# A change to a kernel

A Trainium2 kernel in raw Bass. Each change is traced through the code before it is run; then its result is given, and at the end why.

## The inputs

From the reference program:

~~~python
kernel_name = 'mk_prb_d1_jaxref_r8_7be27f'
_drawn_inputs = setup_inputs
def setup_inputs(seed: int=0):
    np.random.seed(seed)
    _w = jnp.asarray
    def _L0_attn_setup():
        import jax, jax.numpy as jnp
        import numpy as np
        N, L, D_IN, H, HD, D_OUT = (4, 256, 128, 16, 64, 128)
        DIM = H * HD
        key = jax.random.key(seed)
        ks = jax.random.split(key, 5)
        s_in = 1.0 / np.sqrt(D_IN)
        s_d = 1.0 / np.sqrt(DIM)
        return {'data': jax.random.normal(ks[0], (N, L, D_IN), jnp.float32), 'W_qkv': jax.random.uniform(ks[1], (D_IN, 3 * DIM), jnp.float32, -s_in, s_in), 'b_qkv': jax.random.uniform(ks[2], (3 * DIM,), jnp.float32, -s_in, s_in), 'W_out': jax.random.uniform(ks[3], (DIM, D_OUT), jnp.float32, -s_d, s_d), 'b_out': jax.random.uniform(ks[4], (D_OUT,), jnp.float32, -s_d, s_d)}
    _L0_attn_in = _L0_attn_setup()
    def _L0_ffn_setup():
        import jax, jax.numpy as jnp
        import numpy as np
        from jax import lax
        T, B, I, M, O = (32, 64, 128, 128, 128)
        def _xavier(key, shape):
            fan_out, fan_in = shape
            limit = float(np.sqrt(6.0 / (fan_in + fan_out)))
            return jax.random.uniform(key, shape, jnp.float32, -limit, limit)
        key = jax.random.key(seed)
        ks = jax.random.split(key, 9)
        x = jax.random.normal(ks[0], (T, B, I), jnp.float32)
        return {'x': x, 'wf': _xavier(ks[1], (M, I)), 'uf': _xavier(ks[2], (M, M)), 'bf': jnp.zeros((M,), jnp.float32), 'wi': _xavier(ks[3], (M, I)), 'ui': _xavier(ks[4], (M, M)), 'bi': jnp.zeros((M,), jnp.float32), 'wc': _xavier(ks[5], (M, I)), 'uc': _xavier(ks[6], (M, M)), 'bc': jnp.zeros((M,), jnp.float32), 'wo': _xavier(ks[7], (O, I)), 'uo': _xavier(ks[8], (O, M)), 'bo': jnp.zeros((O,), jnp.float32), 'in_c': jnp.zeros((M,), jnp.float32)}
    _L0_ffn_in = _L0_ffn_setup()
    _d = {'L0_attn_data': _L0_attn_in['data'], 'L0_attn_W_qkv': _L0_attn_in['W_qkv'], 'L0_attn_b_qkv': _L0_attn_in['b_qkv'], 'L0_attn_W_out': _L0_attn_in['W_out'], 'L0_attn_b_out': _L0_attn_in['b_out'], 'L0_ffn_wf': _L0_ffn_in['wf'], 'L0_ffn_uf': _L0_ffn_in['uf'], 'L0_ffn_bf': _L0_ffn_in['bf'], 'L0_ffn_wi': _L0_ffn_in['wi'], 'L0_ffn_ui': _L0_ffn_in['ui'], 'L0_ffn_bi': _L0_ffn_in['bi'], 'L0_ffn_wc': _L0_ffn_in['wc'], 'L0_ffn_uc': _L0_ffn_in['uc'], 'L0_ffn_bc': _L0_ffn_in['bc'], 'L0_ffn_wo': _L0_ffn_in['wo'], 'L0_ffn_uo': _L0_ffn_in['uo'], 'L0_ffn_bo': _L0_ffn_in['bo'], 'L0_ffn_in_c': _L0_ffn_in['in_c']}
    _x0 = _d['L0_attn_data']
    _d['L0_attn_data'] = jax.random.normal(jax.random.fold_in(jax.random.key(seed), 1), (8, 512, 128), dtype=_x0.dtype)
    del _x0
    return _d
def setup_inputs(seed=0):
    import zlib
    import numpy as np
    out = dict(_drawn_inputs(seed))
    spreads = {'L0_ffn_bf': (0.0, 0.736),
     'L0_ffn_bi': (0.0, 0.698),
     'L0_ffn_bc': (0.0, 0.1),
     'L0_ffn_bo': (0.0, 0.1),
     'L0_ffn_in_c': (0.0, 0.8)}
    factors = {'L0_attn_W_qkv': 3.775, 'L0_attn_b_out': 3.666}
    for name, (base, spread) in spreads.items():
        noise = np.random.default_rng([zlib.crc32(name.encode()), seed]).standard_normal(out[name].shape)
        drawn = base * np.exp(spread * noise) if base else spread * noise
        out[name] = jnp.asarray(drawn.astype(out[name].dtype))
    for name, factor in factors.items():
        out[name] = (out[name] * factor).astype(out[name].dtype)
    return out
~~~

## The kernel

This version passes the check below. Parts that the changes do not touch are left out, as marked.

~~~python
import concourse.bass as bass
from concourse import mybir
from contextlib import ExitStack
def build_block(nc, data, W_qkv, b_qkv, W_out, b_out, wf, uf, bf, wi, ui, bi, wc, uc, bc, wo, uo, bo, in_c, out):
    f32 = mybir.dt.float32
    f32r = mybir.dt.float32r
    ALU = mybir.AluOpType
    ACT = mybir.ActivationFunctionType
    AX = mybir.AxisListType
    P = 128
    N, L, D = data.shape
    DIM = W_qkv.shape[1] // 3
    PAIRS = DIM // P
    HD = P // 2
    TB = L // P
# ... lines 16 to 23 left out
    data_t = data.rearrange("n (b p) d -> p n b d", p=P)
# ... lines 25 to 29 left out
    with ctx:
        def sb(name, shape, dt=f32):
            return ctx.enter_context(nc.sbuf_tensor(name, shape, dt))
        def sem(name):
            return ctx.enter_context(nc.semaphore(name))
        ident = sb("ident", [P, P])
        ones = sb("ones", [P, HD])
        bcol = sb("bcol", [P, 32])
# ... lines 38 to 48 stand in the diff
        QH = sb("QH", [P, 4, L], f32r)
        QL = sb("QL", [P, 4, L], f32r)
        KH = sb("KH", [P, 4, L], f32r)
        KL = sb("KL", [P, 4, L], f32r)
        MROW = sb("MROW", [P, 2, 2, L], f32r)
        ONEROW = sb("ONEROW", [P, P], f32r)
        PSUMK = sb("PSUMK", [P, 2, 2, L])
        R16 = sb("R16", [P, L // 32])
        RD = sb("RD", [P, 2, L])
# ... lines 58 to 69 stand in the diff
        gwL = sb("gwL", [P, 8, P], f32r)
        DH = sb("DH", [P, L], f32r)
        DL = sb("DL", [P, L], f32r)
# ... lines 73 to 75 left out
        spare = sb("spare", [P, 2])
        stats = sb("stats", [P, N, TB, 6])
# ... lines 78 to 86 stand in the diff
        gw_half = [probs[:, 1, 1, k, :].rearrange("p (w m) -> p w m", m=P) for k in range(2)]
        turned = TG[:, :]
        resid = RES[:, :, :].rearrange("p b (a c) -> p (b a) c", c=32)
        early = state[:, :].rearrange("p (a c) -> p a c", c=32)
        st = ctx.enter_context(nc.psum_tensor("st", [P, 2, 2, L], f32))
        mx = ctx.enter_context(nc.psum_tensor("mx", [P, 2, L], f32))
        pv = ctx.enter_context(nc.psum_tensor("pv", [P, L], f32))
        misc = ctx.enter_context(nc.psum_tensor("misc", [P, L], f32))
        first_v = [pv[:, :], misc[:, :], pv[:, :], misc[:, :]]
        first_q = [st[:, 0, 0, :], st[:, 1, 0, :], pv[:, :], st[:, 0, 0, :]]
        first_k = [st[:, 0, 1, :], st[:, 1, 1, :], misc[:, :], st[:, 0, 1, :]]
        folded = st[:, 0, 0, 0:1]
        q_banks, k_banks = [st[:, 0, 0, :], st[:, 1, 0, :]], [st[:, 0, 1, :], st[:, 1, 1, :]]
        value_banks = [pv[:, :], misc[:, :]]
        GATES = (1, 0, 2)
        gate_banks = [misc[:, :], mx[:, 0, :], mx[:, 1, :]]
        def x_bank(n):
            return pv[:, :] if n else mx[:, 0, :]
        w_banks = [pv[:, :], misc[:, :]]
        passed_sp = sem("passed_sp")
        ld_x0 = sem("ld_x0")
        ld_b, ld_w, ld_wo = sem("ld_b"), sem("ld_w"), sem("ld_wo")
        ld_x = [sem("ld_x12"), sem("ld_x34"), sem("ld_x57")]
        ld_W = [sem("ld_Wq"), sem("ld_Wk"), sem("ld_Wv")]
        id0, id1, ones_set, pads_set, pads_nm, eps_set = sem("id0"), sem("id1"), sem("ones_set"), sem("pads_set"), sem("pads_nm"), sem("eps_set")
        bias_tr, bias_col, bias_half, bias_fold, bias_fin = (sem("bias_tr"), sem("bias_col"), sem("bias_half"),
                                                             sem("bias_fold"), sem("bias_fin"))
        gw_tr, gw_raw, gw_hi, gw_lo = sem("gw_tr"), sem("gw_raw"), sem("gw_hi"), sem("gw_lo")
        bn_part, bn_done, std_done, rstd_done, xn_done, xt_done, xh_done, xl_done = (
            sem("bn_part"), sem("bn_done"), sem("std_done"), sem("rstd_done"), sem("xn_done"), sem("xt_done"),
            sem("xh_done"), sem("xl_done"))
        wh_done, wl_done = sem("wh_done"), [sem("wl_q"), sem("wl_k"), sem("wl_v")]
        v_half, p_half = sem("v_half"), sem("p_half")
        state_done, state_hi, state_lo, gate_done, t_done, ab_done, h_done, ht_done = (
            sem("state_done"), sem("state_hi"), sem("state_lo"), sem("gate_done"), sem("t_done"), sem("ab_done"),
            sem("h_done"), sem("ht_done"))
        q_done, k_done, v_done, den_done, o_done, tr_done = (
            sem("q_done"), sem("k_done"), sem("v_done"), sem("den_done"), sem("o_done"), sem("tr_done"))
        st_done, mx_done, pv_done = sem("st_done"), sem("mx_done"), sem("pv_done")
        v_evac, q_hi, k_hi, exp_done, pv_evac, o_evac = (
            sem("v_evac"), sem("q_hi"), sem("k_hi"), sem("exp_done"),
            sem("pv_evac"), sem("o_evac"))
        q_lo, k_lo, red_done, tt_done, den_used, r16_done, rd_done, out_done = (
            sem("q_lo"), sem("k_lo"), sem("red_done"), sem("tt_done"), sem("den_used"), sem("r16_done"),
            sem("rd_done"), sem("out_done"))
# ... lines 132 to 137 stand in the diff
        def wait(eng, s, value):
            if not (isinstance(value, int) and value <= 0):
# ... lines 140 to 147 stand in the diff
            return STRETCHES * n + j if isinstance(n, int) and n < 2 else N
        def batches(eng, step):
            step(0, True, False)
            step(1, False, False)
# ... lines 152 to 175 stand in the diff
                for a in range(2):
                    for to, of, count in ((0, 0, 32), (32, 0, 64), (96, 32, 32)):
                        sp.dma_start(RX[to:to + count, a, :],
                                     R4[HD * a + of:HD * a + of + count, :]).then_inc(d_r, 16)
            def place_max(t, s):
                sp.wait_ge(tt_done, t + 1)
                wait(sp, st_done, 4 * t - 8 - 4 * (s % 2))
                sp.sem_inc(passed_sp, 1)
                to = MROW[0:HD + 1:HD, s // 2 % 2, s % 2, :].bitcast(f32).rearrange("p (b g i) -> p b g i", b=TB, g=4)
# ... lines 185 to 198 stand in the diff
                    if not (last and j == 3):
                        place_max(8 * n + 2 * j + 2, 2 * j + 2)
                    if last and j == 0:
                        for g in range(4):
                            sp.dma_start(early[32 * g:32 * g + 32, :, :], out_g[0, g, :, :, :]).then_inc(early_in, 16)
                    if last and j == 1:
                        sp.wait_ge(early_done, 1)
                        for g in range(4):
                            sp.dma_start(out_g[0, g, :, :, :], early[32 * g:32 * g + 32, :, :]).then_inc(early_out, 16)
                    if j == 1 and not last:
                        sp.wait_ge(v_done, 8 * n + 8)
# ... lines 210 to 216 stand in the diff
                        sp.wait_ge(out_done, n)
                        sp.sem_inc(passed_sp, 1)
                        for g in range(4):
                            sp.dma_start(out_g[n - 1, g, :, :, :], resid[32 * g:32 * g + 32, :, :]).then_inc(out_rows, 16)
                    if j == 3 and not first:
                        sp.wait_ge(out_rows, 64 * n)
                        sp.sem_inc(passed_sp, 1)
            batches(sp, step)
            sp.dma_start(RES[:, :, :], data_t[:, N - 1, :, :]).then_inc(d_res, 16)
            sp.wait_ge(out_done, N)
            sp.dma_start(out_t[:, N - 1, :, :], RES[:, :, :]).then_inc(out_rows, 16)
            sp.wait_ge(out_rows, 64 * (N - 1) + 16)
            sp.wait_ge(early_out, 64)
        @block.gpsimd
        def _(pool):
            nc.gpsimd.memset(ident[:, :], 0.0).then_inc(id0, 1)
# ... lines 233 to 244 left out
            def lo_weights(i):
                pool.wait_ge(wh_done, i + 1)
                nc.gpsimd.tensor_tensor(WL[:, i * DIM:(i + 1) * DIM], W_raw[:, i * DIM:(i + 1) * DIM],
# ... lines 248 to 255 stand in the diff
                pool.wait_ge(gw_hi, k + 1)
                nc.gpsimd.tensor_tensor(gwL[:, 4 * k:4 * k + 4, :], gw_half[k], gwH[:, 4 * k:4 * k + 4, :],
                                        ALU.subtract).then_inc(gw_lo, 1)
            lo_weights(0)
            lo_weights(2)
# ... lines 261 to 275 stand in the diff
                e = probs[:, s % 2, :, :, :]
                nc.gpsimd.tensor_tensor(PSUMK[:, s % 2, :, :], e[:, :, 0, :], e[:, :, 1, :], ALU.add).then_inc(sum_part, 1)
# ... lines 278 to 287 left out
            def step(n, first, last):
                for j in range(STRETCHES):
                    s, t = 2 * j, 8 * n + 2 * j
                    for k in range(2):
                        first_sum(n, j, t + k, s + k)
                        second_sum(t + k, s + k)
                        third_sum(t + k, s + k)
                        due = STANDARDISED.get((cell_step(n, j), k))
# ... lines 296 to 305 stand in the diff
            act.dma_start(brow[0:3 * PAIRS, :], b_qkv.rearrange("(c r) -> c r", r=P)).then_inc(ld_b, 16)
            for i, v in enumerate((b_out, bf, bi, bc, bo, in_c)):
# ... lines 308 to 310 left out
            def deviation(n0, n1):
                act.wait_ge(bn_done, TB * n1)
# ... lines 313 to 319 stand in the diff
            def tanh_gate(r, k):
                g = GATES[k]
                act.wait_ge(gate_done, 3 * r + k + 1)
                if g == 2:
                    act.wait_ge(state_done, r + 1)
                nc.scalar.activation(tg[:, :] if g == 2 else gate_banks[k], gate_banks[k], ACT.Tanh,
                                     bias=bcol[:, B_C:B_C + 1] if g == 2 else bhalf[:, g:g + 1],
                                     scale=1.0 if g == 2 else 0.5).then_inc(t_done, 1)
            def hi_state(r):
                act.wait_ge(state_done, r + 1)
                nc.scalar.copy(DH[:, :], state[:, :]).then_inc(state_hi, 1)
            def tanh_h(count, out=OT):
                act.wait_ge(h_done, count)
                nc.scalar.activation(out[:, :], misc[:, :], ACT.Tanh, bias=bcol[:, B_O:B_O + 1]).then_inc(ht_done, 1)
            def hi_q(t, s, source):
                act.wait_ge(q_done, t + 1)
                wait(act, st_done, 4 * t - 12)
                nc.scalar.activation(QH[:, s % 4, :], source, ACT.Identity,
                                     bias=bcol[:, s % PAIRS:s % PAIRS + 1]).then_inc(q_hi, 1)
            def hi_k(t, s, source):
                act.wait_ge(k_done, t + 1)
                wait(act, st_done, 4 * t - 12)
                nc.scalar.activation(KH[:, s % 4, :], source, ACT.Identity,
                                     bias=bcol[:, PAIRS + s % PAIRS:PAIRS + s % PAIRS + 1]).then_inc(k_hi, 1)
# ... lines 344 to 360 stand in the diff
                    wait(act, pv_done, t - 1)
                    wait(act, sum_done, t - 1)
                nc.scalar.activation(probs[:, s % 2, :, u, :], st[:, u % 2, :, :], ACT.Exp,
                                     scale=SCALE).then_inc(exp_done, 1)
            def hi_gates(k):
# ... lines 366 to 368 left out
                nc.scalar.mul(gwH[:, 4 * k:4 * k + 4, :], w_banks[k].rearrange("p (w m) -> p w m", m=P),
# ... lines 370 to 374 left out
            nc.scalar.copy(bcol[:, 0:BIASES], misc[:, 0:BIASES]).then_inc(bias_col, 1)
# ... lines 376 to 390 left out
            def evac_values(t, j):
                for k in range(2):
                    evac_v(6 + t, 1 if j < 2 else 0, 2 * (j % 2) + k, value_banks[k])
            def step(n, first, last):
                for j in range(STRETCHES):
# ... lines 396 to 402 stand in the diff
                    if first and j == 0:
                        hi_k(2, 2, first_k[2])
                    for u in range(1, TB):
                        exps(t, s, u)
                    if first and j == 0:
# ... lines 408 to 411 left out
                    for u in range(TB):
# ... lines 413 to 425 left out
                    if j == 1 and not first and r == N:
                        tanh_h(n if last else n - 1)
                    if last and j == 0:
                        tanh_h(N - 2, tg)
# ... lines 430 to 436 stand in the diff
        @block.vector
# ... lines 438 to 444 stand in the diff
                for b in range(TB):
                    dve.wait_ge(bn_part, TB * n + b + 1)
                    nc.vector.bn_aggr(mv[:, n, b, :], stats[:, n, b, :]).then_inc(bn_done, 1)
# ... lines 448 to 454 left out
            def invert(k, n0, n1):
                dve.wait_ge(std_done, k + 1)
                nc.vector.reciprocal(rstd[:, n0:n1, :], std[:, n0:n1, :]).then_inc(rstd_done, 1)
# ... lines 458 to 464 stand in the diff
                nc.vector.tensor_tensor(WL[:, i * DIM:(i + 1) * DIM], W_raw[:, i * DIM:(i + 1) * DIM],
# ... lines 466 to 472 stand in the diff
            def forget(r):
                dve.wait_ge(t_done, 3 * r + 2)
                dve.wait_ge(state_done, r + 1)
                nc.vector.scalar_tensor_tensor(mx[:, 0, :], mx[:, 0, :], 1.0, state[:, :], ALU.add, ALU.mult).then_inc(ab_done, 1)
            def admit(r):
                dve.wait_ge(t_done, 3 * r + 3)
                nc.vector.scalar_tensor_tensor(tg[:, :], misc[:, :], 1.0, tg[:, :], ALU.add, ALU.mult).then_inc(ab_done, 1)
            def update(r):
                dve.wait_ge(ab_done, 2 * r + 2)
                nc.vector.scalar_tensor_tensor(state[:, :], mx[:, 0, :], 0.5, tg[:, :], ALU.mult, ALU.add).then_inc(state_done, 1)
            def lo_k(t, s, source):
                dve.wait_ge(k_hi, t + 1)
                nc.vector.scalar_tensor_tensor(KL[:, s % 4, :], source,
                                               bcol[:, PAIRS + s % PAIRS:PAIRS + s % PAIRS + 1],
                                               KH[:, s % 4, :], ALU.add, ALU.subtract).then_inc(k_lo, 1)
            def lo_q(t, s, source):
                dve.wait_ge(q_hi, t + 1)
                nc.vector.scalar_tensor_tensor(QL[:, s % 4, :], source, bcol[:, s % PAIRS:s % PAIRS + 1],
                                               QH[:, s % 4, :], ALU.add, ALU.subtract).then_inc(q_lo, 1)
            def maxima(t, s, b):
                if b == 0:
                    wait(dve, tt_done, t - 1)
                dve.wait_ge(mx_done, 4 * t + b + 1)
                nc.vector.tensor_reduce(NM[:, s % 2, 0:2 * TB].rearrange("p (h b) -> p h b", h=2)[:, :, b],
                                        mx[:, :, :], AX.X, ALU.max, negate=True).then_inc(red_done, 1)
            def turn_max(n, t, s):
                dve.wait_ge(red_done, 4 * t + 4)
                wait(dve, d_m[s % 2], placed(n, s) - 64)
                nc.vector.transpose(TT[:, s % 2, :], NM[:, s % 2, :]).then_inc(tt_done, 1)
            def divisors(t, s, source, count):
                r = RD[:, s % 2, :]
                dve.wait_ge(den_done, count)
                wait(dve, norm_done, t - 1)
                nc.vector.transpose(r, source).then_inc(den_used, 1)
# ... lines 507 to 509 left out
                nc.vector.transpose(r.rearrange("p (c j) -> p c j", j=32),
                                    R16[:, :].unsqueeze(2).to_broadcast([P, L // 32, 32])).then_inc(rd_done, 1)
# ... lines 512 to 516 left out
            def fill_divisors(n, j, t, a):
                dve.wait_ge(d_r, 96 * (fours(n, j) - 1))
# ... lines 519 to 532 stand in the diff
                    nc.vector.scalar_tensor_tensor(OT[:, :], (mx[:, 0, :] if last else mx[:, 1, :]), bfin[:, :], OT[:, :], ALU.add,
# ... lines 534 to 539 stand in the diff
                dve.wait_ge(d_res, 64 * n + 64)
                nc.vector.tensor_tensor(resid, turned.rearrange("p (j c) -> p j c", c=32), resid, ALU.add).then_inc(out_done, 1)
# ... lines 542 to 553 left out
            nc.vector.tensor_scalar(bhalf[:, :], bcol[:, B_F:B_F + 2], 0.5, None, ALU.mult).then_inc(bias_half, 1)
            nc.vector.tensor_scalar(state[:, :], bcol[:, IN_C:IN_C + 1].to_broadcast([P, L]), 2.0, None,
                                    ALU.mult).then_inc(state_done, 1)
# ... lines 557 to 579 left out
            def step(n, first, last):
                for j in range(STRETCHES):
# ... lines 582 to 628 left out
                    if j == 2 and not first:
                        finish(n - 1)
                    if last and j == 0:
# ... lines 632 to 638 stand in the diff
                        invert_four(n, j)
                    if first and j == 1:
                        invert(2, 3, N)
# ... lines 642 to 648 stand in the diff
            nc.vector.tensor_tensor(RES[:, :, :], misc[:, :].rearrange("p (b d) -> p b d", d=D), RES[:, :, :],
                                    ALU.add).then_inc(out_done, 1)
        @block.tensor
        def _(pe):
            def product(dst, terms):
                for i, (stationary, moving) in enumerate(terms):
                    last = nc.tensor.matmul(dst, stationary, moving, start=(i == 0), stop=(i == len(terms) - 1))
                return last
            pe.wait_ge(id1, 1)
# ... lines 658 to 668 stand in the diff
                        pe.wait_ge(state_lo, at + 1)
                    last = nc.tensor.matmul(dst[:, :], stationary, moving, start=(i == 0), stop=(i == 5))
                last.then_inc(done, 1)
# ... lines 672 to 679 stand in the diff
                    for h in range(2):
                        dst, terms = groups[h ^ swap]
                        stationary, moving = terms[i]
                        last = nc.tensor.matmul(dst, stationary[OWN[h], :], moving[OWN[h], :], start=(slot == 0),
# ... lines 684 to 686 left out
                        if slot == 5:
                            last.then_inc(done[h ^ swap], 1)
            def project_pair(s, k, t, slots):
                groups = []
                for column, dst in ((0, q_banks[k]), (DIM, k_banks[k])):
# ... lines 692 to 698 left out
            def project_values(t, j, slots, staged):
# ... lines 700 to 705 left out
                if 0 in slots:
                    wait(pe, pv_evac, t)
                    if j == 2:
                        pe.wait_ge(d_xs, staged)
# ... lines 710 to 712 left out
            def project_v(half, tb, hi=XSH, lo=XSL, dst=misc):
                c = slice(2 * DIM + half * L, 2 * DIM + (half + 1) * L)
                b = slice(tb * P, (tb + 1) * P)
                product(dst[:, :], [(hi[:, b], WH[:, c]), (lo[:, b], WH[:, c]),
                                    (hi[:, b], WL[:, c])]).then_inc(v_done, 1)
            def score_maxima(t, s, b):
# ... lines 719 to 721 left out
                wait(pe, red_done, 4 * t + b)
# ... lines 723 to 726 left out
            def scores(n, t, s, u, parts=range(4)):
                b = slice(u * P, (u + 1) * P)
                terms = ((KH, QH), (KH, QL), (KL, QH))
                if 0 in parts:
                    wait(pe, exp_done, 4 * t + u - 1)
# ... lines 732 to 752 left out
            def sums(t, s, dst):
                pe.wait_ge(sum_done, t + 1)
                for h in range(2):
                    last = nc.tensor.matmul(dst[OWN[h], :], ones[:, :], PSUMK[:, s % 2, h, :], start=True, stop=True)
                last.then_inc(den_done, 1)
            def four_sums(t):
# ... lines 759 to 762 left out
                        last = nc.tensor.matmul(st[g:g + 32, 1, 1, :], ones[:, 0:32], PSUMK[:, a, h, :], start=True,
                                                stop=True, tile_position=(0, g))
# ... lines 765 to 771 stand in the diff
                pe.wait_ge(o_evac, n + 1)
                for b in range(TB):
                    last = nc.tensor.transpose(misc[:, b * P:(b + 1) * P], OT[:, b * P:(b + 1) * P], ident[:, :])
                last.then_inc(tr_done, 1)
            def turn_gates(k):
                pe.wait_ge(ld_w, 16 * 8)
                for i in range(4):
                    last = nc.tensor.transpose(w_banks[k][:, i * P:(i + 1) * P], w_raw[:, 4 * k + i, :], ident[:, :])
                last.then_inc(gw_tr, 1)
            def fold(pairs):
                for c in pairs:
                    last = nc.tensor.matmul(folded, WO[:, c, :], bcol[:, B_V + c:B_V + c + 1], start=(c == 0),
# ... lines 784 to 788 left out
            nc.tensor.transpose(misc[:, 0:BIASES], brow[0:BIASES, :], ident[0:BIASES, 0:BIASES]).then_inc(bias_tr, 1)
            pe.wait_ge(xl_done, 1)
# ... lines 791 to 802 left out
            pe.wait_ge(ld_wo, 16)
# ... lines 804 to 806 left out
            for tb in range(2, TB):
                pe.wait_ge(v_evac, tb - 1)
                project_v(0, tb, XH[:, 0, :], XL[:, 0, :], first_v[tb])
            score_maxima(0, 0, 3)
            for k in range(2):
                pe.wait_ge(v_evac, 3 + k)
                turn_gates(k)
            fold((2, 3, 4))
# ... lines 815 to 826 stand in the diff
                    ahead = not (last and j >= 2)
                    coming = not (last and j == 3)
                    if first and j == 0:
# ... lines 830 to 868 left out
                    elif coming:
                        if not first and j == 2:
                            pe.wait_ge(o_evac, n)
                        pe.wait_ge(state_done, r + 1)
# ... lines 873 to 879 left out
                    else:
                        staged = 32 * n + 64
                        wait(pe, four_turned, fours(n, j) - 1)
# ... lines 883 to 917 left out
                    elif ahead:
# ... lines 919 to 925 left out
                        score_maxima(t + 3, s + 3, 3)
# ... lines 927 to 957 stand in the diff
                        pe.wait_ge(pv_evac, t)
                    if r + 1 < N:
                        pe.wait_ge(xl_done, r + 2)
                    pe.wait_ge(exp_done, 4 * t + 4)
                    pe.wait_ge(v_evac, 8 * n + (4 if j < 2 else 8))
# ... lines 963 to 974 left out
                    elif j == 1:
# ... lines 976 to 983 left out
                    else:
                        sums(t + 1, s + 1, st[:, 0, 0, :])
# ... lines 986 to 994 stand in the diff
        'L0_ffn_uo', 'L0_ffn_bo', 'L0_ffn_in_c']
# ... lines 996 to 1011 left out
~~~

## The check

Each version is built for the chip and then run in the instruction-level simulator with its race detector on. The run must end, and the outputs must be finite and agree with the reference within bounds. A version can fail by a data race, a semaphore race, a deadlock, NaN or inf, wrong values, a read of memory that it has not written, or a refusal by the build. The simulator fills memory that was never written with NaN and refuses most reads of bytes that still belong to an earlier tile. The race detector takes semaphore waits and drains, with what follows from them, as order. Queue order serves between TensorE's matmuls and transposes, except in the row-tile case below; on another engine it does not order a compute instruction's write after an earlier compute instruction's read, whatever the distance. It also counts as data races, when nothing orders them, two engines on one PSUM bank and 32-partition quadrant, reads included; two matmuls from different row tiles of one tiling mode into one bank and quadrant; and two Pool instructions in which different Q7 cores both read or both write the same 16 partitions, the cores being counted from each operand's start partition. A wait on an engine's compute instruction covers its earlier compute instructions. Most reads of SBUF or PSUM bytes last written under another tensor's name are refused, padding included.

## Change 1, to the kernel above

~~~diff
--- before.py
+++ after.py
@@ -38,11 +38,13 @@
         bhalf = sb("bhalf", [P, 2])
         bfin = sb("bfin", [P, 1])
         probs = sb("probs", [P, 2, 2, TB, L])
-        XH = sb("XH", [P, N, L], f32r)
-        XL = sb("XL", [P, N, L], f32r)
+        XH = sb("XH", [P, 2, L], f32r)
+        XL = sb("XL", [P, 2, L], f32r)
         WH = sb("WH", [P, 3 * DIM], f32r)
         WL = sb("WL", [P, 3 * DIM], f32r)
         WO = sb("WO", [P, PAIRS, D])
+        WOH = sb("WOH", [P, PAIRS, D], f32r)
+        WOL = sb("WOL", [P, PAIRS, D], f32r)
         VALL = sb("VALL", [P, TB, DIM])
         XSH = sb("XSH", [P, L], f32r)
         XSL = sb("XSL", [P, L], f32r)
@@ -58,12 +60,13 @@
         SD = sb("SD", [P, L])
         R4 = sb("R4", [P, L // 32])
         RX = sb("RX", [P, 2, L // 32])
-        PV2 = sb("PV2", [P, 2, L])
-        AT = sb("AT", [P, PAIRS, L])
+        U = sb("U", [P, 4, L])
+        AH = sb("AH", [P, PAIRS, L], f32r)
+        AL = sb("AL", [P, PAIRS, L], f32r)
         OT = sb("OT", [P, L])
         TG = sb("TG", [P, L])
         RES = sb("RES", [P, TB, D])
-        XR = sb("XR", [P, N - 3, TB, D])
+        XN = sb("XN", [P, 3, TB, D])
         state = sb("state", [P, L])
         tg = sb("tg", [P, L])
         gwH = sb("gwH", [P, 8, P], f32r)
@@ -78,9 +81,15 @@
         std = sb("std", [P, N, TB])
         mv = sb("mv", [P, N, TB, 2])
         rstd = sb("rstd", [P, N, TB])
-        x_at = AT[:, 0:3, :].rearrange("p n (b d) -> p n b d", d=D)
+        def blocks_of(tile):
+            return tile.rearrange("p (b d) -> p b d", d=D)
+        x_later = [blocks_of(OT[:, :]), blocks_of(TG[:, :])]
         def x_raw(n):
-            return x_at[:, n, :, :] if n < 3 else XR[:, n - 3, :, :]
+            if n < 3:
+                return XN[:, n, :, :]
+            return (blocks_of(OT[:, :]), blocks_of(TG[:, :]), RES[:, :, :], blocks_of(U[:, 2, :]),
+                    blocks_of(U[:, 3, :]))[n - 3]
+        x_store = nc.dram_tensor("x_store", [N, 2, P, L], f32, kind="Internal").ap()
         W_raw = probs[:, 0, :, :, :].rearrange("p a b l -> p (a b l)")[:, 0:3 * DIM]
         w_raw = probs[:, 1, 0, 0:2, :].rearrange("p b (w i) -> p (b w) i", w=4)
         brow = probs[0:32, 1, 0, 2, 0:P]
@@ -132,6 +141,9 @@
         sum_part, sum_done, norm_done, last_norm = sem("sum_part"), sem("sum_done"), sem("norm_done"), sem("last_norm")
         d_m, d_r = [sem("d_m_even"), sem("d_m_odd")], sem("d_r")
         out_turned = sem("out_turned")
+        wo_hi, wo_lo, ah_done, al_done = sem("wo_hi"), sem("wo_lo"), sem("ah_done"), sem("al_done")
+        ld_again = [sem("ld_again6"), sem("ld_again7")]
+        d_store, d_last, d_first = [sem("d_store_even"), sem("d_store_odd")], sem("d_last"), sem("d_first")
         early_in, early_turned, early_done, early_out = sem("early_in"), sem("early_turned"), sem("early_done"), sem("early_out")
         four_done, four_turned, four_inverted = sem("four_done"), sem("four_turned"), sem("four_inverted")
         d_xs, d_res, out_rows = sem("d_xs"), sem("d_res"), sem("out_rows")
@@ -140,8 +152,8 @@
                 eng.wait_ge(s, value)
         def fours(n, j):
             return STRETCHES * n + j + 1
-        def unnormalised(s):
-            return AT[:, s % PAIRS, :] if s % PAIRS >= 2 else PV2[:, s % PAIRS, :]
+        def joined(s):
+            return U[:, s % 4, :]
         def placed(n, s):
             return (STRETCHES * n + s // 2 + 1) * 64
         def cell_step(n, j):
@@ -152,24 +164,30 @@
             with eng.Fori(2, N - 1) as n:
                 step(n, False, False)
             step(N - 1, False, True)
-        STANDARDISED = {(0, 0): 2, (2, 0): 3, (2, 1): 4, (3, 0): 5, (4, 0): 6, (5, 0): 7}
+        STANDARDISED = {(0, 0): 2, (2, 0): 3, (2, 1): 4, (3, 0): 5, (3, 1): 6, (4, 0): 7}
         block = ctx.enter_context(nc.Block())
         @block.sync
         def _(sp):
-            sp.dma_start(x_raw(0), data_t[:, 0, :, :]).then_inc(ld_x0, 16)
+            sp.dma_start(XN[:, 0, :, :], data_t[:, 0, :, :]).then_inc(ld_x0, 16)
             for i in range(2):
                 sp.dma_start(W_raw[:, i * DIM:(i + 1) * DIM], W_qkv[:, i * DIM:(i + 1) * DIM]).then_inc(ld_W[i], 16)
-            sp.dma_start(x_at[:, 1:3, :, :], data_t[:, 1:3, :, :]).then_inc(ld_x[0], 16)
+            sp.dma_start(XN[:, 1:3, :, :], data_t[:, 1:3, :, :]).then_inc(ld_x[0], 16)
             sp.dma_start(W_raw[:, 2 * DIM:3 * DIM], W_qkv[:, 2 * DIM:3 * DIM]).then_inc(ld_W[2], 16)
             for i, w in enumerate((wf, wi, wc, wo, uf, ui, uc, uo)):
                 sp.dma_start(w_raw[:, i, :], w).then_inc(ld_w, 16)
             sp.dma_start(WO[:, :, :], Wo_v).then_inc(ld_wo, 16)
-            sp.dma_start(XR[:, 0:2, :, :], data_t[:, 3:5, :, :]).then_inc(ld_x[1], 16)
-            sp.dma_start(XR[:, 2:N - 3, :, :], data_t[:, 5:N, :, :]).then_inc(ld_x[2], 16)
-            def stage_x(n):
-                sp.wait_ge(xl_done, n + 1 if isinstance(n, int) else N)
-                sp.dma_start(XSH[:, :].bitcast(f32), XH[:, n, :].bitcast(f32)).then_inc(d_xs, 16)
-                sp.dma_start(XSL[:, :].bitcast(f32), XL[:, n, :].bitcast(f32)).then_inc(d_xs, 16)
+            for n in range(3, N):
+                sp.dma_start(x_raw(n), data_t[:, n, :, :]).then_inc(ld_x[1 if n < 5 else 2], 16)
+            def store_x(n):
+                sp.wait_ge(xl_done, n + 1)
+                sp.dma_start(x_store[n, 0, :, :], XH[:, n % 2, :].bitcast(f32)).then_inc(d_store[n % 2], 16)
+                sp.dma_start(x_store[n, 1, :, :], XL[:, n % 2, :].bitcast(f32)).then_inc(d_store[n % 2], 16)
+            def load_x(n, hi, lo, landed):
+                for i in range(2):
+                    if not isinstance(n, int) or n % 2 == i:
+                        sp.wait_ge(d_store[i], 32 * (n // 2 + 1) if isinstance(n, int) else 32 * (N // 2))
+                sp.dma_start(hi.bitcast(f32), x_store[n, 0, :, :]).then_inc(landed, 16)
+                sp.dma_start(lo.bitcast(f32), x_store[n, 1, :, :]).then_inc(landed, 16)
             def spread_divisors(n, j):
                 sp.wait_ge(four_inverted, fours(n, j) - 1)
                 sp.sem_inc(passed_sp, 1)
@@ -185,14 +203,30 @@
                 for g in range(4):
                     of = 32 * g
                     sp.dma_start(to[:, :, g, :], TT[of:of + 2 * TB, s % 2, :]).then_inc(d_m[s % 2], 16)
-            stage_x(0)
+            sp.wait_ge(xl_done, 1)
+            sp.dma_start(XSH[:, :].bitcast(f32), XH[:, 0, :].bitcast(f32)).then_inc(d_xs, 16)
+            sp.dma_start(XSL[:, :].bitcast(f32), XL[:, 0, :].bitcast(f32)).then_inc(d_xs, 16)
+            store_x(0)
             sp.wait_ge(pads_set, 4)
             place_max(0, 0)
             place_max(1, 1)
             def step(n, first, last):
                 for j in range(STRETCHES):
+                    if cell_step(n, j) == 3:
+                        for i in range(2):
+                            sp.wait_ge(xn_done, TB * (4 + i))
+                            sp.dma_start(x_later[i], data_t[:, 6 + i, :, :]).then_inc(ld_again[i], 16)
+                    if 0 < cell_step(n, j) < N:
+                        store_x(cell_step(n, j))
                     if not (first and j == 0):
                         spread_divisors(n, j)
+                    if j == 0 and cell_step(n, j) == N:
+                        sp.wait_ge(state_done, N + 1)
+                        if last:
+                            load_x(0, XH[:, 1, :], XL[:, 1, :], d_first)
+                        load_x(n - 1, XH[:, 0, :], XL[:, 0, :], d_last)
+                    if cell_step(n, j) == 4:
+                        sp.wait_ge(xn_done, TB * 6)
                     if j == 0 and not first:
                         for g in range(4):
                             sp.dma_start(resid[32 * g:32 * g + 32, :, :], data_g[n - 1, g, :, :, :]).then_inc(d_res, 16)
@@ -210,7 +244,7 @@
                         sp.wait_ge(q_done, 8 * n + 8)
                         sp.wait_ge(k_done, 8 * n + 8)
                         sp.sem_inc(passed_sp, 1)
-                        stage_x(n + 1)
+                        load_x(n + 1, XSH[:, :], XSL[:, :], d_xs)
                     if not (last and j == 3):
                         place_max(8 * n + 2 * j + 3, 2 * j + 3)
                     if j == 2 and not first:
@@ -248,8 +282,12 @@
                                         WH[:, i * DIM:(i + 1) * DIM], ALU.subtract).then_inc(wl_done[i], 1)
             def standardise(n):
                 pool.wait_ge(rstd_done, 2 if n < 3 else 3)
+                wait(pool, xt_done, n - 2)
+                if n >= 6:
+                    pool.wait_ge(ld_again[n - 6], 16)
+                source = x_raw(n) if n < 6 else x_later[n - 6]
                 for b in range(TB):
-                    nc.gpsimd.tensor_scalar(x_raw(n)[:, b, :], x_raw(n)[:, b, :], mv[:, n, b, 0:1], rstd[:, n, b:b + 1],
+                    nc.gpsimd.tensor_scalar(XN[:, n % 3, b, :], source[:, b, :], mv[:, n, b, 0:1], rstd[:, n, b:b + 1],
                                             ALU.subtract, ALU.mult).then_inc(xn_done, 1)
             def lo_gates(k):
                 pool.wait_ge(gw_raw, k + 1)
@@ -261,15 +299,14 @@
             standardise(1)
             for k in range(2):
                 lo_gates(k)
-            def normalise(n, t, s, first):
+            def normalise(t, s):
                 pool.wait_ge(rd_done, t + 1)
                 pool.wait_ge(pv_evac, t + 1)
-                if first and s < 2:
-                    pool.wait_ge(xt_done, s + 1)
-                elif s % PAIRS == 0:
-                    pool.wait_ge(o_done, n)
-                nc.gpsimd.tensor_tensor(AT[:, s % PAIRS, :], unnormalised(s), RD[:, s % 2, :],
-                                        ALU.mult).then_inc(norm_done, 1)
+                nc.gpsimd.tensor_tensor(joined(s), joined(s), RD[:, s % 2, :], ALU.mult).then_inc(norm_done, 1)
+            def lo_out(t, s):
+                pool.wait_ge(ah_done, t + 1)
+                nc.gpsimd.tensor_tensor(AL[:, s % PAIRS, :], joined(s), AH[:, s % PAIRS, :],
+                                        ALU.subtract).then_inc(al_done, 1)
             def first_sum(n, j, t, s):
                 pool.wait_ge(exp_done, 4 * t + 2)
                 wait(pool, four_done, fours(n, j) - 1)
@@ -296,10 +333,15 @@
                         if due:
                             standardise(due)
                     if last and j == 3:
-                        normalise(n, t, s, first)
+                        normalise(t, s)
                     elif not (first and j == 0):
-                        normalise(n, t - 2, s - 2, first)
-                        normalise(n, t - 1, s - 1, first)
+                        normalise(t - 2, s - 2)
+                        normalise(t - 1, s - 1)
+                        lo_out(t - 2, s - 2)
+                        lo_out(t - 1, s - 1)
+                    if first and j == 0:
+                        pool.wait_ge(wo_hi, 1)
+                        nc.gpsimd.tensor_tensor(WOL[:, :, :], WO[:, :, :], WOH[:, :, :], ALU.subtract).then_inc(wo_lo, 1)
             batches(pool, step)
         @block.scalar
         def _(act):
@@ -313,7 +355,10 @@
                 nc.scalar.activation(std[:, n0:n1, :], mv[:, n0:n1, :, 1], ACT.Sqrt, bias=epst[:, :]).then_inc(std_done, 1)
             def hi_x(n):
                 act.wait_ge(xt_done, n + 1)
-                nc.scalar.copy(XH[:, n, :], x_bank(n)).then_inc(xh_done, 1)
+                if n >= 2:
+                    act.wait_ge(d_store[n % 2], 32 * (n // 2))
+                    act.wait_ge(state_done, n)
+                nc.scalar.copy(XH[:, n % 2, :], x_bank(n)).then_inc(xh_done, 1)
             def hi_weights(i):
                 act.wait_ge(ld_W[i], 16)
                 nc.scalar.copy(WH[:, i * DIM:(i + 1) * DIM], W_raw[:, i * DIM:(i + 1) * DIM]).then_inc(wh_done, 1)
@@ -344,17 +389,17 @@
             def evac_v(projected, half, tb, source):
                 act.wait_ge(v_done, projected)
                 nc.scalar.copy(VALL[:, tb, half * L:(half + 1) * L], source).then_inc(v_evac, 1)
-            def evac_pv(n, t, s):
+            def evac_pv(t, s):
                 act.wait_ge(pv_done, t + 1)
-                start = isinstance(n, int) and n == 0
-                if start:
-                    if s == 2:
-                        act.wait_ge(xt_done, 3)
-                elif s in (0, 1):
-                    act.wait_ge(norm_done, t - 7)
-                elif s == 2:
-                    act.wait_ge(o_done, n)
-                nc.scalar.copy(unnormalised(s), value_banks[s % 2]).then_inc(pv_evac, 1)
+                wait(act, al_done, t - 3)
+                if isinstance(t, int) and t == 2:
+                    act.wait_ge(bn_done, TB * N)
+                nc.scalar.copy(joined(s), value_banks[s % 2]).then_inc(pv_evac, 1)
+            def hi_out(n, t, s):
+                act.wait_ge(norm_done, t + 1)
+                if s == 0:
+                    wait(act, o_done, n)
+                nc.scalar.copy(AH[:, s % PAIRS, :], joined(s)).then_inc(ah_done, 1)
             def exps(t, s, u):
                 act.wait_ge(st_done, 4 * t + u + 1)
                 if u == 0:
@@ -396,7 +441,9 @@
                     s, t, r = 2 * j, 8 * n + 2 * j, cell_step(n, j)
                     ahead = not (last and j >= 2)
                     if not (first and j == 0):
-                        evac_pv(n, t - 1, s - 1)
+                        evac_pv(t - 1, s - 1)
+                    if not (first and j < 2):
+                        hi_out(n, t - 3, s - 3)
                     if first and j == 0:
                         hi_q(2, 2, first_q[2])
                     exps(t, s, 0)
@@ -430,7 +477,12 @@
                     if last and j == 2:
                         act.wait_ge(out_turned, N - 1)
                         tanh_h(N)
-                    evac_pv(n, t, s)
+                    evac_pv(t, s)
+                    if first and j == 0:
+                        act.wait_ge(ld_wo, 16)
+                        nc.scalar.copy(WOH[:, :, :], WO[:, :, :]).then_inc(wo_hi, 1)
+                    elif not (last and j == 3):
+                        hi_out(n, t - 2, s - 2)
                     if first and j == 1:
                         deviation(3, N)
             batches(act, step)
@@ -438,7 +490,7 @@
         def _(dve):
             nc.vector.memset(epst[:, :], EPS).then_inc(eps_set, 1)
             def spread(n, blocks=range(TB)):
-                dve.wait_ge(ld_x[(n - 1) // 2 if n < 5 else 2] if n else ld_x0, 16)
+                dve.wait_ge(ld_x[(n - 1) // 2 if n < 5 else 2] if n else ld_x0, 16 if n < 3 else 32 if n < 5 else 48)
                 for b in blocks:
                     nc.vector.bn_stats(stats[:, n, b, :], x_raw(n)[:, b, :]).then_inc(bn_part, 1)
             def aggregate(n):
@@ -458,7 +510,7 @@
             def standardise(n):
                 dve.wait_ge(rstd_done, 1)
                 for b in range(TB):
-                    nc.vector.tensor_scalar(x_raw(n)[:, b, :], x_raw(n)[:, b, :], mv[:, n, b, 0:1], rstd[:, n, b:b + 1],
+                    nc.vector.tensor_scalar(XN[:, n % 3, b, :], x_raw(n)[:, b, :], mv[:, n, b, 0:1], rstd[:, n, b:b + 1],
                                             ALU.subtract, ALU.mult).then_inc(xn_done, 1)
             def lo_weights(i):
                 dve.wait_ge(wh_done, i + 1)
@@ -466,7 +518,7 @@
                                         WH[:, i * DIM:(i + 1) * DIM], ALU.subtract).then_inc(wl_done[i], 1)
             def lo_x(n):
                 dve.wait_ge(xh_done, n + 1)
-                nc.vector.tensor_tensor(XL[:, n, :], x_bank(n), XH[:, n, :], ALU.subtract).then_inc(xl_done, 1)
+                nc.vector.tensor_tensor(XL[:, n % 2, :], x_bank(n), XH[:, n % 2, :], ALU.subtract).then_inc(xl_done, 1)
             def lo_state(r):
                 dve.wait_ge(state_hi, r + 1)
                 nc.vector.tensor_tensor(DL[:, :], state[:, :], DH[:, :], ALU.subtract).then_inc(state_lo, 1)
@@ -519,14 +571,14 @@
                 wait(dve, norm_done, t - 3 + a)
                 nc.vector.transpose(RD[:, a, :].rearrange("p (c j) -> p c j", j=32),
                                     RX[:, a, :].unsqueeze(2).to_broadcast([P, L // 32, 32])).then_inc(rd_done, 1)
-            def normalise(n, t, s):
+            def normalise(t, s):
                 dve.wait_ge(rd_done, t + 1)
                 dve.wait_ge(pv_evac, t + 1)
-                nc.vector.tensor_tensor(AT[:, s % PAIRS, :], unnormalised(s), RD[:, s % 2, :],
-                                        ALU.mult).then_inc(norm_done, 1)
+                nc.vector.tensor_tensor(joined(s), joined(s), RD[:, s % 2, :], ALU.mult).then_inc(norm_done, 1)
             def join(n, last=False):
                 dve.wait_ge(o_done, n + 1)
                 if isinstance(n, int) and n == 0:
+                    dve.wait_ge(xn_done, TB * 7)
                     nc.vector.tensor_scalar(OT[:, :], mx[:, 1, :], bfin[:, :], None, ALU.add).then_inc(o_evac, 1)
                 else:
                     dve.wait_ge(ht_done, n + 1 if isinstance(n, int) else n)
@@ -534,6 +586,8 @@
                                                    ALU.add).then_inc(o_evac, 1)
             def turn_out(n):
                 dve.wait_ge(o_evac, n + 1)
+                if isinstance(n, int) and n == 0:
+                    dve.wait_ge(xn_done, TB * N)
                 nc.vector.transpose(turned, OT[:, :]).then_inc(out_turned, 1)
             def finish(n):
                 dve.wait_ge(out_turned, n + 1)
@@ -632,7 +686,7 @@
                         add_early()
                     if last and j == 3:
                         for k in range(2):
-                            normalise(n, t - 2 + k, s - 2 + k)
+                            normalise(t - 2 + k, s - 2 + k)
                         divisors(t, s, mx[:, 1, :], 1)
                         divisors(t + 1, s + 1, st[:, 0, 0, :], 2)
                     else:
@@ -642,7 +696,7 @@
             batches(dve, step)
             dve.wait_ge(pv_done, 8 * N)
             dve.wait_ge(rd_done, 8 * N)
-            nc.vector.tensor_tensor(AT[:, PAIRS - 1, :], misc[:, :], RD[:, 1, :], ALU.mult).then_inc(last_norm, 1)
+            nc.vector.tensor_tensor(joined(PAIRS - 1), misc[:, :], RD[:, 1, :], ALU.mult).then_inc(last_norm, 1)
             join(N - 1, True)
             dve.wait_ge(tr_done, 1)
             dve.wait_ge(d_res, 64 * (N - 1) + 16)
@@ -658,11 +712,11 @@
             def turn_x(n):
                 pe.wait_ge(xn_done, TB * n + TB)
                 for b in range(TB):
-                    last = nc.tensor.transpose(x_bank(n)[:, b * P:(b + 1) * P], x_raw(n)[:, b, :], ident[:, :])
+                    last = nc.tensor.transpose(x_bank(n)[:, b * P:(b + 1) * P], XN[:, n % 3, b, :], ident[:, :])
                 last.then_inc(xt_done, 1)
-            def recurrence(g, n, done, at, dst=misc):
-                for i, (stationary, moving) in enumerate([(gwH[:, g, :], XH[:, n, :]), (gwL[:, g, :], XH[:, n, :]),
-                                                          (gwH[:, g, :], XL[:, n, :]), (gwH[:, 4 + g, :], DH[:, :]),
+            def recurrence(g, hi, lo, done, at, dst=misc):
+                for i, (stationary, moving) in enumerate([(gwH[:, g, :], hi), (gwL[:, g, :], hi),
+                                                          (gwH[:, g, :], lo), (gwH[:, 4 + g, :], DH[:, :]),
                                                           (gwL[:, 4 + g, :], DH[:, :]), (gwH[:, 4 + g, :], DL[:, :])]):
                     if i == 3:
                         pe.wait_ge(state_hi, at + 1)
@@ -672,8 +726,8 @@
             def project(n, s, column, done, dst):
                 nn = n + s // PAIRS
                 c = slice(column + (s % PAIRS) * P, column + (s % PAIRS) * P + P)
-                product(dst[:, :], [(WH[:, c], XH[:, nn, :]), (WL[:, c], XH[:, nn, :]),
-                                     (WH[:, c], XL[:, nn, :])]).then_inc(done, 1)
+                product(dst[:, :], [(WH[:, c], XH[:, nn % 2, :]), (WL[:, c], XH[:, nn % 2, :]),
+                                     (WH[:, c], XL[:, nn % 2, :])]).then_inc(done, 1)
             def pair_of_halves(groups, slots, halved, done):
                 for slot in slots:
                     swap, i = slot // 3, slot % 3
@@ -765,7 +819,15 @@
                 last.then_inc(four_done, 1)
             def project_out(dst, pairs=range(PAIRS)):
                 for c in pairs:
-                    last = nc.tensor.matmul(dst, WO[:, c, :], AT[:, c, :], start=(c == 0), stop=(c == PAIRS - 1))
+                    for i, (stationary, moving) in enumerate([(WOH[:, c, :], AH[:, c, :]), (WOL[:, c, :], AH[:, c, :]),
+                                                              (WOH[:, c, :], AL[:, c, :])]):
+                        last = nc.tensor.matmul(dst, stationary, moving, start=(c == 0 and i == 0),
+                                                stop=(c == PAIRS - 1 and i == 2))
+                if c == PAIRS - 1:
+                    last.then_inc(o_done, 1)
+            def project_whole(dst, pairs):
+                for c in pairs:
+                    last = nc.tensor.matmul(dst, WO[:, c, :], joined(c), start=False, stop=(c == PAIRS - 1))
                 if c == PAIRS - 1:
                     last.then_inc(o_done, 1)
             def turn_out(n):
@@ -815,12 +877,12 @@
             pe.wait_ge(ones_set, 1)
             pe.wait_ge(pads_set, 4)
             pe.wait_ge(d_xs, 32)
-            def gates(r, evacuated):
+            def gates(r, evacuated, which=range(3)):
                 pe.wait_ge(xl_done, r + 1)
-                for k in range(3):
+                for k in which:
                     if k == 1:
                         pe.wait_ge(red_done, evacuated)
-                    recurrence(GATES[k], r, gate_done, r, gate_banks[k])
+                    recurrence(GATES[k], XH[:, r % 2, :], XL[:, r % 2, :], gate_done, r, gate_banks[k])
             def step(n, first, last):
                 for j in range(STRETCHES):
                     s, t, r = 2 * j, 8 * n + 2 * j, cell_step(n, j)
@@ -927,31 +989,37 @@
                     if r + 1 < N:
                         pe.wait_ge(v_evac, 6 + t)
                         turn_x(r + 1)
-                    if j == 1 and not first:
-                        pe.wait_ge(v_evac, 6 + t)
-                        if r == N:
-                            recurrence(3, n - 1, h_done, N)
-                        pe.wait_ge(red_done, 4 * (t + 4))
-                        pe.wait_ge(norm_done, 8 * n)
-                        project_out(mx[:, 1, :])
                     if r < N:
                         pe.wait_ge(v_evac, 6 + t)
                         pe.wait_ge(gw_lo, 2)
+                        gates(r, 4 * (t + 4), (0,))
+                    if j == 1 and not first:
+                        if r == N:
+                            pe.wait_ge(v_evac, 6 + t)
+                            pe.wait_ge(d_last, 32 * (n - 1))
+                            recurrence(3, XH[:, 0, :], XL[:, 0, :], h_done, N)
+                        pe.wait_ge(red_done, 4 * (t + 4))
+                        pe.wait_ge(wo_lo, 1)
+                        pe.wait_ge(al_done, 8 * n)
+                        project_out(mx[:, 1, :])
+                    if r < N:
+                        gates(r, 4 * (t + 4), (1,))
                         if j == 1 and not first:
                             pe.wait_ge(o_evac, n)
-                        gates(r, 4 * (t + 4))
+                        gates(r, 4 * (t + 4), (2,))
                     if last and j == 0:
                         pe.wait_ge(v_evac, 6 + t)
-                        recurrence(3, 0, h_done, N)
+                        pe.wait_ge(d_first, 32)
+                        recurrence(3, XH[:, 1, :], XL[:, 1, :], h_done, N)
                     if last and j == 2:
                         pe.wait_ge(pv_evac, t)
-                        recurrence(3, N - 1, h_done, N)
+                        recurrence(3, XSH[:, :], XSL[:, :], h_done, N)
                     if last and j == 3:
                         pe.wait_ge(pv_evac, t)
-                        pe.wait_ge(norm_done, 8 * N - 4)
+                        pe.wait_ge(al_done, 8 * N - 4)
                         project_out(mx[:, 0, :], range(PAIRS - 4))
                         pe.wait_ge(norm_done, 8 * N - 2)
-                        project_out(mx[:, 0, :], range(PAIRS - 4, PAIRS - 2))
+                        project_whole(mx[:, 0, :], range(PAIRS - 4, PAIRS - 2))
                     if ahead:
                         pe.wait_ge(v_evac, 6 + t)
                     else:
@@ -986,9 +1054,9 @@
                         values(n, t + 1, s + 1)
             batches(pe, step)
             pe.wait_ge(norm_done, 8 * N - 1)
-            project_out(mx[:, 0, :], (PAIRS - 2,))
+            project_whole(mx[:, 0, :], (PAIRS - 2,))
             pe.wait_ge(last_norm, 1)
-            project_out(mx[:, 0, :], (PAIRS - 1,))
+            project_whole(mx[:, 0, :], (PAIRS - 1,))
             turn_out(N - 1)
 _INS = ['L0_attn_data', 'L0_attn_W_qkv', 'L0_attn_b_qkv', 'L0_attn_W_out', 'L0_attn_b_out', 'L0_ffn_wf', 'L0_ffn_uf',
         'L0_ffn_bf', 'L0_ffn_wi', 'L0_ffn_ui', 'L0_ffn_bi', 'L0_ffn_wc', 'L0_ffn_uc', 'L0_ffn_bc', 'L0_ffn_wo',
~~~

### Trace

1. The diff in order.
   - Buffers: `XH`/`XL` shrink from N to 2 slots. `WOH`/`WOL`, `U`, `AH`/`AL` and `XN` replace `PV2`, `AT` and `XR`. Raw x3 to x7 move to `OT`, `TG`, `RES`, `U[2]`, `U[3]`. DRAM `x_store` is new.
   - Ten semaphores are added. `STANDARDISED` puts 6 at (3,1) and 7 at (4,0).
   - sync: per-batch loads, `store_x`, `load_x`, reloads of x6/x7, waits before `RES` is reused.
   - gpsimd: `standardise` into `XN[n % 3]`, in-place `normalise`, `lo_out`, `WOL`.
   - scalar: waits in `hi_x` and `evac_pv`, new `hi_out`, `WOH`.
   - vector: `spread` counts, two `xn_done` waits, last product into `joined(7)`.
   - tensor: slot indices, three-term `project_out`, `project_whole`, `gates` split around `project_out`.

2. Space in bytes per partition, with N=8, L=512. `XH`/`XL`: -24576. `AT` to `AH`+`AL`: +16384. `PV2` to `U`: +4096. `XR` (10240) to `XN` (6144): -4096. `WOH`+`WOL`: +8192. The sum is 0, so the allocation does not grow. Ten more semaphores are small beside the 256 on the core that the Trainium skill's overview gives, of which some are reserved.

3. Raw loads. `ld_x[1]` gets 2x16 and `ld_x[2]` gets 3x16. `spread` waits 16 for n=1,2, 32 for n=3,4 and 48 for n>=5. Every wait is the full sum, so each covers all of its DMAs.

4. Can `XN` slots be overwritten early? `wait(pool, xt_done, n - 2)`: n=3 waits 1 (turn_x(0)), n=5 waits 3, n=7 waits 5 (turn_x(4), issued in stretch 3, while standardise(7) sits in stretch 4). The transpose of n-3 is complete each time, and the supply arrives in time.

5. x6 and x7 reloaded. sync in stretch 3 waits `xn_done` 16, after which x3 has left `OT`, then 20, after which x4 has left `TG`. standardise(4) is at (2,1), a stretch earlier, so no cycle forms. gpsimd waits `ld_again[n - 6]` 16. `join(0)` writes `OT` only after `xn_done` 28 (x6 consumed), and `turn_out(0)` writes `TG` after 32 (x7). `RES` is refilled at cell step 4 after 24 (x5). All three reuses are ordered.

6. `U[2]`/`U[3]` hold raw x6/x7, read only by bn_stats. `evac_pv` at t=2 waits `bn_done` 32; t=3 follows it on ScalarE. Deadlock? `deviation(3, N)` needed the same 32 at the end of that stretch. Now `hi_out(0)` stands before it and waits `norm_done` 1, from gpsimd in stretch 1 after `rd_done` 1. On VectorE the printed `invert(2, 3, N)` stands after `invert_four` at the stretch's end, and the body that fills divisors comes earlier. gpsimd's sums for t=3 need exps that ScalarE issues before `evac_pv(2)`. The chain ends.

7. Two-slot `XH`/`XL`. `hi_x(2)` waits `d_store[0]` 32 and `state_done` 2; `update(0)` brings `state_done` to 2, after all three gates of cell 0. `hi_x(7)` waits `d_store[1]` 96 and `state_done` 7, which `update(5)` gives. VectorE's write of `XL` follows through `xh_done`. The first `XSH` copy also reads slot 0; TensorE waited `d_xs` 32 before turn_x(2), whose `xt_done` `hi_x(2)` needs. Would `hi_x` hang? TensorE itself waits `state_done` r+1 before turn_x(r+1), so that value is there already.

8. Store semaphores: can store 4 help meet a wait for 64 on `d_store[0]`? Store 4 needs `xl_done` 5, hence `hi_x(4)`, which waited 64. So no DMA of one parity overlaps the previous pair, the hazard the Trainium skill's DMA page warns of. Loads: n=0 loads x1 after odd 32; n=1 loads x2 after even 64; in the loop both must reach 128 = 4x32. DRAM reads follow their writes.

9. `load_x(n - 1)` into `XH[0]` at j=0, n>=2. At n=2 `state_done` 9 shows gates 7 finished, and `d_store` 128 shows the store's reads finished. At n=3 the earlier reader is recurrence 3 in n=2, j=1; `spread_divisors` on sync has waited `four_inverted` 12, which follows later TensorE work. `d_last` is 32(n-1): 32 at n=2, 192 at n=7, for six loads. `XH[1]` takes x0 once, with `d_first` 32. Batch 7 uses `XSH`, last loaded at n=6, and the last step does not overwrite it.

10. Could `store_x(r)` ahead of `spread_divisors` block sync? It needs `xl_done` r+1, and TensorE waits `xl_done` r+2 already within stretch r before `values`. So the value belongs to the previous stretch.

11. `U` reuse. `evac_pv(t)` waits `al_done` t-3, which is lo_out(t-4); that follows hi_out and normalise of t-4. `hi_out` order: stretch 1 does 0; stretch 2 does 1, 2; last j=2 does 57, 58; last j=3 does 59, total 60. `lo_out` also reaches 60. lo_out(t-1) waits for a hi_out at the start of the next ScalarE stretch, behind evac_pv(t+1), which needs al_done only t-2 and values(t+1), neither depending on that lo_out. No cycle.

12. `AH`/`AL` reuse. At j=1 hi_out(8n) waits `o_done` n; project_out(n-1) needs `al_done` 8n, whose hi_out(8n-1) is at the start of the same ScalarE stretch. `AL` follows through `ah_done`. `WOH`/`WOL` are covered by `wo_lo`, whose gpsimd instruction waited `wo_hi`.

13. Gates split: gate 0 to `misc` after `v_evac` 6+t, project_out to `mx[:, 1]`, gate 1 to `mx[:, 0]` after red_done, then `o_evac` n before gate 2 takes `mx[:, 1]`. VectorE's join already preceded the gate products, so it waits on nothing newly blocked.

14. Last batch. Pairs 0 to 3 use `AH`/`AL` after al_done 60. Pairs 4, 5 are `U[0]`, `U[1]` after norm_done 62; pair 6 is `U[2]` after 63; pair 7 is `U[3]` after `last_norm`. Only c=0, i=0 starts; one stop, one o_done. Can VectorE's increments meet ScalarE's wait for norm_done 60? `fill_divisors` with a=1 waits norm_done 60 on VectorE first, so no. VectorE's write of `U[3]` follows pv_done 64, issued after TensorE's al_done 60 wait, so lo_out(59) has read.

15. Legality and values: gpsimd touches only SBUF. The f32r hi/lo forms match the weights' pattern, and the f32 tail adds the same products. Parts of the step bodies are left out, so a hidden order could still matter. The riskiest access is the reload of `XH[0]` over its earlier readers, closed by `sp.wait_ge(state_done, N + 1)` and the `four_inverted` wait. No fault was found; the forecast is a pass.

Verdict before the run: it passes the check (chance of passing: 84 in 100).

### Result

The version passed the check. It also gave the right result on a Trainium2 chip.

## Why change 1 passed

A near version failed with a semaphore race:

~~~text
SemaphoreRace: Activation (I-1420) waits for semaphore $184 d_store >= 32, which can be met by SP (I-75) (incremented it to 16), SP (I-76) (incremented it to 32) and also by SP (I-103) (incremented it to 48), SP (I-104) (incremented it to 64): on hardware the wait may pass after either.
~~~

From that version to this one (the hunks that bear on the fault; 3 others are left out):

~~~diff
--- before.py
+++ after.py
@@ -181,8 +181,10 @@
             def store_x(n):
                 sp.wait_ge(xl_done, n + 1)
-                sp.dma_start(x_store[n, 0, :, :], XH[:, n % 2, :].bitcast(f32)).then_inc(d_store, 16)
-                sp.dma_start(x_store[n, 1, :, :], XL[:, n % 2, :].bitcast(f32)).then_inc(d_store, 16)
+                sp.dma_start(x_store[n, 0, :, :], XH[:, n % 2, :].bitcast(f32)).then_inc(d_store[n % 2], 16)
+                sp.dma_start(x_store[n, 1, :, :], XL[:, n % 2, :].bitcast(f32)).then_inc(d_store[n % 2], 16)
             def load_x(n, hi, lo, landed):
-                sp.wait_ge(d_store, 32 * (n + 1) if isinstance(n, int) else 32 * N)
+                for i in range(2):
+                    if not isinstance(n, int) or n % 2 == i:
+                        sp.wait_ge(d_store[i], 32 * (n // 2 + 1) if isinstance(n, int) else 32 * (N // 2))
                 sp.dma_start(hi.bitcast(f32), x_store[n, 0, :, :]).then_inc(landed, 16)
                 sp.dma_start(lo.bitcast(f32), x_store[n, 1, :, :]).then_inc(landed, 16)
@@ -355,5 +357,5 @@
                 act.wait_ge(xt_done, n + 1)
                 if n >= 2:
-                    act.wait_ge(d_store, 32 * (n - 1))
+                    act.wait_ge(d_store[n % 2], 32 * (n // 2))
                     act.wait_ge(state_done, n)
                 nc.scalar.copy(XH[:, n % 2, :], x_bank(n)).then_inc(xh_done, 1)
~~~

The easiest place to break was the two-slot `XH`/`XL` with stores in flight. `hi_x(2)` overwrites slot 0 and must know that store 0 has been read out. The near version waited `d_store >= 32` on one semaphore. Its message says that this can be met by SP I-75 and I-76 and also by I-103 and I-104. The counts it gives, 16 and 32, then 48 and 64, are those of stores 0 and 1. Store 1 needs only `xl_done` 2, so both pairs could be in flight, and their partial increments could sum to 32 before store 0 had finished. The message says that the wait may pass after either, and the Trainium skill's DMA page states the hazard of partial increments for two DMAs in flight on one semaphore.

Here `.then_inc(d_store[n % 2], 16)` splits the count by slot. `act.wait_ge(d_store[n % 2], 32 * (n // 2))` asks for the exact total of that parity's earlier stores. The next store of that parity waits `xl_done` n+1, which needs `hi_x(n)`, which has already passed the wait. So no later increment can help meet it. `load_x` in the loop waits for 128 on both parities, the sum of all four pairs. `ld_again` is split likewise, one DMA per semaphore. The printed message names only `d_store`.

The trace in hindsight. The forecast was right. Step 8 decided it: it asked whether store 4 could help meet a wait for 64 and closed it through `xl_done` 5 and `hi_x(4)`. Step 7 gave the correct slot counts, 32 for `hi_x(2)` and 96 for `hi_x(7)`. Its `state_done` counts hold too: the initial write of `state` counts 1, so `update(0)` brings it to 2 and `update(5)` to 7. Steps 6, 9, 11 and 13 lean in part on left-out step bodies for the order on VectorE and ScalarE. The pass settles those doubts for the simulator, and the chip run gave the right result.

To carry over. When a buffer shrinks to two slots with DMAs reading each, check for every wait on the DMA semaphore that each increment it does not count is ordered after the wait or after the increments it counts; one semaphore per slot gives that here.
